# A change to a kernel

A Trainium2 kernel in raw Bass. Each change is traced through the code before it is run; then its result is given, and at the end why.

## The inputs

From the reference program:

~~~python
kernel_name = 'mk_adj_ffn_d1_adj_r2_495cfe'
_drawn_inputs = setup_inputs
def setup_inputs(seed: int=0):
    np.random.seed(seed)
    _w = jnp.asarray
    def _rec_inputs():
        import jax
        import jax.numpy as jnp
        _gk = jax.random.key(seed)
        x = 4.136e-05 + 0.9999 * jax.random.normal(jax.random.fold_in(_gk, 1), (2048, 256), jnp.float32)
        _a = jax.random.bernoulli(jax.random.fold_in(_gk, 2), 0.00195312, (2048, 2048))
        _a = jnp.logical_or(_a, jnp.swapaxes(_a, -1, -2))
        _af = _a.astype(jnp.float32)
        adj = _af
        return (x, adj)
    x, adj = _rec_inputs()
    def _L0_gnn_setup():
        import jax, jax.numpy as jnp
        import numpy as np
        N = 8192
        D_IN = 256
        D_OUT = 256
        AVG_DEG = 32.0
        key = jax.random.key(seed)
        k1, k2, k3, k4 = jax.random.split(key, 4)
        p = AVG_DEG / N
        adjacency = (jax.random.uniform(k1, (N, N)) < p).astype(jnp.float32)
        adjacency = jnp.maximum(adjacency, adjacency.T)
        node_degree = jnp.sum(adjacency, axis=1, keepdims=True) + 1.0
        x = jax.random.normal(k2, (N, D_IN), dtype=jnp.float32)
        W = jax.random.normal(k3, (D_IN, D_OUT), dtype=jnp.float32) * (1.0 / np.sqrt(D_IN))
        b = jax.random.normal(k4, (D_OUT,), dtype=jnp.float32) * 0.01
        return {'x': x, 'adjacency': adjacency, 'node_degree': node_degree, 'W': W, 'b': b}
    _L0_gnn_all = _L0_gnn_setup()
    _L0_gnn_in = {k: v for k, v in _L0_gnn_all.items() if k in ('W', 'b')}
    del _L0_gnn_all
    def _L0_ffn_setup():
        import jax, jax.numpy as jnp
        import numpy as np
        E = 8
        K = 1
        D = 256
        I = 1024
        B, T = (2, 1024)
        key = jax.random.key(seed)
        ks = jax.random.split(key, 7)
        s = 0.02
        x = jax.random.normal(ks[0], (B, T, D), jnp.float32)
        gate_w = jax.random.normal(ks[1], (E, D), jnp.float32) * s
        w1 = jax.random.normal(ks[2], (E, I, D), jnp.float32) * s
        w2 = jax.random.normal(ks[3], (E, D, I), jnp.float32) * s
        w3 = jax.random.normal(ks[4], (E, I, D), jnp.float32) * s
        sw1 = jax.random.normal(ks[5], (I, D), jnp.float32) * s
        sw2 = jax.random.normal(ks[6], (D, I), jnp.float32) * s
        return {'x': x, 'gate_w': gate_w, 'w1': w1, 'w2': w2, 'w3': w3, 'sw1': sw1, 'sw2': sw2}
    _L0_ffn_all = _L0_ffn_setup()
    _L0_ffn_in = {k: v for k, v in _L0_ffn_all.items() if k in ('gate_w', 'w1', 'w2', 'w3', 'sw1', 'sw2')}
    del _L0_ffn_all
    return {'x': x, 'adj': adj, 'L0_gnn_W': _L0_gnn_in['W'], 'L0_gnn_b': _L0_gnn_in['b'], 'L0_ffn_gate_w': _L0_ffn_in['gate_w'], 'L0_ffn_w1': _L0_ffn_in['w1'], 'L0_ffn_w2': _L0_ffn_in['w2'], 'L0_ffn_w3': _L0_ffn_in['w3'], 'L0_ffn_sw1': _L0_ffn_in['sw1'], 'L0_ffn_sw2': _L0_ffn_in['sw2']}
def setup_inputs(seed=0):
    import zlib
    import numpy as np
    out = dict(_drawn_inputs(seed))
    spreads = {}
    factors = {'L0_gnn_b': 8.0}
    for name, (base, spread) in spreads.items():
        noise = np.random.default_rng([zlib.crc32(name.encode()), seed]).standard_normal(out[name].shape)
        drawn = base * np.exp(spread * noise) if base else spread * noise
        out[name] = jnp.asarray(drawn.astype(out[name].dtype))
    for name, factor in factors.items():
        out[name] = (out[name] * factor).astype(out[name].dtype)
    return out
~~~

## The kernel

This version passes the check below. Parts that the changes do not touch are left out, as marked.

~~~python
# ... lines 1 to 4 stand in the diff
F32R = mybir.dt.float32r
BF16 = mybir.dt.bfloat16
I32 = mybir.dt.int32
U32 = mybir.dt.uint32
ALU = mybir.AluOpType
ACT = mybir.ActivationFunctionType
AX_X = mybir.AxisListType.X
P = 128
BANK = 512
EPS = 1e-5
def gnn_moe(nc, x_in, adj_t, w_in, b_in, gate_t, experts, sw1_t, sw2_t, out):
    N, D = out.shape
    E = gate_t.shape[1]
    I = sw1_t.shape[1]
    NT = N // P
    KD = D // P
    NI = I // P
    QT = BANK // P
    NQ = NT // QT
    CJ = 2
    NC = NT // CJ
    RAW = 4
    TURN = NT - 4
    AR = 4
    HALF = 2 * P
    NB = 2 * NQ * NI
    STEPS = NT + E - 1
# ... lines 32 to 48 left out
    def place(name, shape, dtype, at=None):
        n = size[dtype]
        for k in shape[1:]:
            n *= k
        n = (n + 31) // 32 * 32
        where = top if at is None else at
        t = nc.alloc_sbuf_tensor_at(name, shape, dtype, offset=where[0])
        where[0] += n
        assert where[0] <= nc.sbuf_usable_end, (name, where[0])
        return t
    resid = place("resid", [P, NT, D], F32)
    y_at = [top[0]]
    rows = place("rows", [P, NT, ROW], F32)
    norm = rows[:, :, 0:D]
    xfT_hi = place("xfT_hi", [P, 2, KD, BANK], F32R)
    xfT_lo = place("xfT_lo", [P, 2, KD, BANK], F32R)
    y_rows = place("y_rows", [P, STEPS, D], F32, y_at)
    assert y_at[0] <= top[0]
    gel = place("gel", [P, 2, HALF], F32)
    gel_hi = place("gel_hi", [P, 2, HALF], F32R)
    gel_lo = place("gel_lo", [P, 2, HALF], F32R)
    xs = place("xs", [P, XR, ROW], F32)
    pad_row = place("pad_row", [P, ROW], F32)
    xsT_hi = place("xsT_hi", [P, KD, P], F32R)
    xsT_lo = place("xsT_lo", [P, KD, P], F32R)
    ident = place("ident", [P, P], F32)
    ident_r = place("ident_r", [P, P], F32R)
    ones = place("ones", [P, P], BF16)
    before = place("before", [P, P], BF16)
    gate_r = place("gate_r", [P, KD, 2 * E], F32R)
    gate_out = place("gate_out", [P, BANK], F32)
    gate_raw = place("gate_raw", [P, KD, E], F32)
    e_less = place("e_less", [P, NT, E], F32)
    k128 = place("k128", [P, E, NT], F32)
    s_iota = place("s_iota", [P, STEPS, E], F32)
    upto = place("upto", [P, E, E], F32)
    eps = place("eps", [P, 1], F32)
    stats = place("stats", [P, QT, 6], F32)
# ... lines 87 to 92 stand in the diff
    logit = place("logit", [P, NT, E], F32)
    top1 = place("top1", [P, QT], F32)
    choice = place("choice", [P, QT], F32)
    hot = place("hot", [P, QT, E], F32)
    hot_b = place("hot_b", [P, NT, E], BF16)
    r_a = place("r_a", [P, QT, E], F32)
    rank_base = place("rank_base", [P, E], F32)
    first_row = place("first_row", [P, E], F32)
    counts = place("counts", [P, E], F32)
    gap = place("gap", [P, E], F32)
    weight = place("weight", [P, 3, QT], F32)
    tiles = place("tiles", [P, E], F32)
    ends = place("ends", [P, E], F32)
    r_e = place("r_e", [P, E, NT], F32)
    r_s = place("r_s", [P, STEPS, E], F32)
    pos_f = place("pos_f", [P, QT], F32)
    fill_row = place("fill_row", [P, E], I32)
    step_row = place("step_row", [P, STEPS], I32)
    step_at = place("step_at", [P, STEPS], F32)
    pos = place("pos", [P, NT], U32)
    step_f = place("step_f", [P, STEPS], F32)
    step_chunks = place("step_chunks", [P, STEPS], I32)
    step_i = place("step_i", [P, STEPS], I32)
    step_slot = place("step_slot", [P, STEPS], I32)
    end_i = place("end_i", [P, E], I32)
    table_use = place("table_use", [P, 1], F32)
    row_token = place("row_token", [P, STEPS], U32)
    sw_at = [top[0]]
    sw1_hi = place("sw1_hi", [P, KD, I], F32R)
    sw1_lo = place("sw1_lo", [P, KD, I], F32R)
    sw2_r = place("sw2_r", [P, NI, 2, D], F32R)
    sil = place("sil", [P, I], F32, sw_at)
    hid = place("hid", [P, I], F32, sw_at)
    hidT_hi = place("hidT_hi", [P, NI, P], F32R, sw_at)
    hidT_lo = place("hidT_lo", [P, NI, P], F32R, sw_at)
    eraw_more = place("eraw_more", [P, EC - ER, ECW], F32, sw_at)
    assert sw_at[0] <= top[0]
    eraw = place("eraw", [P, ER, ECW], F32)
    front = [top[0]]
    ering = place("ering", [P, 2, 2, WCOL], F32R)
    zz = place("zz", [P, NT, 2, D], F32R, front)
    araw = place("araw", [P, RAW, CJ, BANK], F32, front)
    a_hi = place("a_hi", [P, AR, BANK], F32R, front)
    a_lo = place("a_lo", [P, AR, BANK], F32R, front)
    sw1_raw = place("sw1_raw", [P, KD, I], F32, front)
    sw2_raw = place("sw2_raw", [P, NI, D], F32, front)
    w_raw = place("w_raw", [P, KD, D], F32, front)
    w_hi = place("w_hi", [P, KD, D], F32R, front)
    w_lo = place("w_lo", [P, KD, D], F32R, front)
    bias = place("bias", [P, D], F32, front)
    agg_at = [front[0]]
    xnT_hi = place("xnT_hi", [P, 2, KD, P], F32R, front)
    xnT_lo = place("xnT_lo", [P, 2, KD, P], F32R, front)
    agg = place("agg", [P, QT, D], F32, agg_at)
# ... lines 147 to 154 stand in the diff
    STORE_FROM = 3 * EC + ER
    with ExitStack() as ctx:
        bank = [ctx.enter_context(nc.psum_tensor(f"bank{i}", [P, BANK], F32)) for i in range(8)]
        def acc(q, it):
            return bank[(4 if q % 2 else 0) + it]
        def other(q):
            return 0 if q % 2 else 4
        def xf_bank(q, b):
            return bank[other(q + 1) + b]
        def gate_bank(q):
            return bank[4 if q == NQ - 1 else other(q + 1) + 2]
        def logit_in(q):
            return bank[(4, 0, 7, 5)[q]][:, 0:QT * 2 * E]
        def rank_in(q, first, n):
            at = QT * 2 * E + first
            return bank[(4, 0, 7, 5)[q]][:, at:at + n]
        def degree_in(q):
            return bank[other(q) + (3 if q > 0 else 1)][:, 0:QT]
        def up_bank(m):
            stage = min(m // (2 * NI), NQ - 2)
            return bank[(4 if m >= (2 * NQ - 1) * NI else other(stage + 1)) + m % 2]
        def shared_bank(hq, k):
            if hq % 2:
                return acc(min(hq // 2 + 1, NQ - 1), 2 + k)
            return bank[other(min(hq // 2, NQ - 2) + 1) + 2 + k]
        def sem(name):
            return ctx.enter_context(nc.semaphore(name))
# ... lines 182 to 190 left out
        dve_consts = sem("dve_consts")
# ... lines 192 to 196 left out
        var_ready = sem("var_ready")
# ... lines 198 to 206 left out
        z_copied = sem("z_copied")
        bias_added = sem("bias_added")
        adj_hi_ok = sem("adj_hi_ok")
        adj_lo_ok = sem("adj_lo_ok")
        adj_counted = sem("adj_counted")
        agg_tile = sem("agg_tile")
        agg_sum = sem("agg_sum")
        deg_ps = sem("deg_ps")
        dinv_ok = sem("dinv_ok")
        agg_copied = sem("agg_copied")
        agg_free = sem("agg_free")
        xfT_ps = sem("xfT_ps")
        xfT_hi_ok = sem("xfT_hi_ok")
        xfT_lo_ok = sem("xfT_lo_ok")
        gate_ps = sem("gate_ps")
        gate_copied = sem("gate_copied")
        logit_ps = sem("logit_ps")
        logit_ok = sem("logit_ok")
        sh_ps = sem("sh_ps")
        sh_gelu = sem("sh_gelu")
        sh_hi = sem("sh_hi")
        sh_lo = sem("sh_lo")
        sh_used = sem("sh_used")
        sh_free = sem("sh_free")
        hot_ok = sem("hot_ok")
        rank_ps = sem("rank_ps")
# ... lines 233 to 239 stand in the diff
        filled = sem("filled")
        ehi_first = [sem(f"ehi_first{h}") for h in range(3)]
        ehi_loaded = [sem(f"ehi_loaded{h}") for h in range(3)]
        eraw_loaded = [sem(f"eraw_loaded{s}") for s in range(EC)]
        elo_ok = sem("elo_ok")
        xs_loaded = [sem(f"xs_loaded{s}") for s in range(XR)]
        xsT_ps = sem("xsT_ps")
        xsT_hi_ok = sem("xsT_hi_ok")
        xsT_lo_ok = sem("xsT_lo_ok")
        up_ps = sem("up_ps")
        silu_ok = sem("silu_ok")
        hid_ok = sem("hid_ok")
        hidT_ps = sem("hidT_ps")
        hidT_hi_ok = sem("hidT_hi_ok")
        hidT_lo_ok = sem("hidT_lo_ok")
        steps_done = sem("steps_done")
        y_copied = sem("y_copied")
        y_ok = sem("y_ok")
        token_ok = sem("token_ok")
        x2_stored = sem("x2_stored")
        out_stored = sem("out_stored")
        def two_tiles(xfT, q, b):
            return xfT[:, q % 2, :, b * HALF:(b + 1) * HALF].rearrange("p k (t n) -> p t k n", t=2)
        def raw_at(e, c):
            slot = c % ER if isinstance(e, int) and e < 2 else c
            return slot, eraw[:, slot, :] if slot < ER else eraw_more[:, slot - ER, :]
# ... lines 266 to 284 left out
        def _(sp):
            def rows_of_x(first, last, loaded):
                sp.dma_start(resid[:, first:last, :], x_in[:, first:last, :]).then_inc(loaded, 16)
# ... lines 288 to 304 left out
            def rows_of_out(first, last):
                sp.dma_start(out[first * P:last * P, :].rearrange("(t p) d -> p t d", p=P), resid[:, first:last, :]
# ... lines 307 to 340 left out
        def _(pool):
# ... lines 342 to 370 left out
            def adj_lows(q, first, last):
                for j in range(first, last):
# ... lines 373 to 402 left out
                    h = EP.index(c * ECW)
                    if first:
                        pool.wait_ge(ehi_first[h], 16)
                    else:
                        pool.wait_ge(ehi_loaded[h], e * 16)
                raw_slot, raw = raw_at(e, c)
                pool.wait_ge(eraw_loaded[raw_slot], raws_loaded(e, c))
                pool.tensor_tensor(ering[:, slot, 1, c * ECW:(c + 1) * ECW], raw,
                                   ering[:, slot, 0, c * ECW:(c + 1) * ECW].bitcast(F32),
                                   ALU.subtract).then_inc(elo_ok, 1)
            def expert(e, slot, last=None, ahead=None, next_at=EC - 3):
                for c in range(EC):
                    static = isinstance(e, int)
                    if c == EC // 4 and last is not None:
                        pool.wait_ge(steps_done, last)
                        if static:
                            low(e, slot, c)
                        expert_high(e, slot, 2)
                        if static:
                            continue
                    if c == next_at and ahead is not None:
                        pool.wait_ge(xsT_ps, ahead)
                        if static:
                            low(e, slot, c)
                        expert_high(e + 1, 1 - slot, 0)
                        expert_high(e + 1, 1 - slot, 1)
# ... lines 429 to 434 stand in the diff
                    pool.indirect_dma_start(out=sorted_x,
                                            out_offset=bass.IndirectOffsetOnAxis(ap=pos[:, t:t + 1], axis=0),
                                            in_=rows[:, t, :], in_offset=None).then_inc(scattered, 16)
            first_lows()
            adj_lows(1, 0, AR)
            for q in range(1, NQ):
                adj_lows(q, AR, NT)
                if q >= 2:
# ... lines 443 to 448 stand in the diff
            shared_lows(LAST, 2)
            pool.wait_ge(agg_sum, NQ)
            pool.wait_ge(adj_counted, NQ * NT)
# ... lines 452 to 463 stand in the diff
                shared_lows(LAST + 18 + 2 * i, 2)
            pool.wait_ge(elo_ok, MORE)
            for c in range(MORE, EC):
                low(0, 0, c, True)
            pool.wait_ge(routed, 1)
            expert(1, 1, ahead=end_of(0), next_at=EC - 1)
            with pool.Fori(1, E // 2 - 1) as pair:
                for u in range(2):
                    expert(pair * 2 + u, u, end_of(pair * 2 + (u - 2)), ahead=end_of(pair * 2 + (u - 1)))
            expert(E - 2, 0, end_of(E - 4), ahead=end_of(E - 3))
            expert(E - 1, 1, end_of(E - 3))
            pool.wait_ge(x2_stored, 16 * (1 + NT // 2))
            for s in range(STEPS):
                pool.wait_ge(token_ok, s + 1)
                pool.wait_ge(y_ok, s + 1)
                pool.indirect_dma_start(out=out, out_offset=bass.IndirectOffsetOnAxis(ap=row_token[:, s:s + 1], axis=0),
                                        in_=y_rows[:, s, :], in_offset=None, bounds_check=NT * P - 1,
                                        oob_is_err=False, compute_op=ALU.add).then_inc(out_stored, 16)
        @block.scalar
        def _(act):
            act.dma_start(w_raw[:], w_in.rearrange("(k p) n -> p k n", p=P)).then_inc(w_loaded, 16)
            def load_table(function):
                act.activation(table_use[:], eps[:], function)
            def stds(k, first=0, last=QT):
                act.wait_ge(var_ready, QT * k + last)
                act.activation(std[:, first:last], mv[:, first:last, 1], ACT.Sqrt, bias=eps[:, 0:1]
                               ).then_inc(std_ready, 1)
            def scaled_rows(t, k):
                act.wait_ge(scale_ready, k)
                act.activation(norm[:, t, :], resid[:, t, :], ACT.Identity, bias=shift[:, t % QT:t % QT + 1],
                               scale=rstd[:, t % QT:t % QT + 1]).then_inc(ln_ready, 1)
# ... lines 495 to 510 left out
            act.wait_ge(dve_consts, 1)
            load_table(ACT.Sqrt)
            stds(0, 0, 1)
# ... lines 514 to 518 left out
            stds(0, 1, QT)
            act.wait_ge(consts, 1)
            act.activation(ident_r[:], ident[:], ACT.Copy).then_inc(split_hi, 1)
            xn_high(1)
            LATER = (6, 9)
            for t in range(NT):
                z_high(t)
                if t != 2 and t + 2 < NT:
                    xn_high(4 if t == 3 else t + 2)
                if t % QT == 1 and 1 < t // QT + 1 < NQ:
                    stds(t // QT + 1)
                adj_high(t % (RAW * CJ), t // (RAW * CJ) + 1, t - AR + 1 if t >= AR else None)
                if t == 1:
                    stds(1)
                if t == 3:
                    xn_high(5)
                if QT <= t + 3 < NT:
                    scaled_rows(t + 3, (t + 3) // QT)
                if t == LATER[0]:
                    act.dma_start(gate_raw[:], gate_t.rearrange("(k p) n -> p k n", p=P)).then_inc(gate_loaded, 16)
                    act.dma_start(sw1_raw[:], sw1_t.rearrange("(k p) n -> p k n", p=P)).then_inc(shared_loaded, 16)
                elif t == LATER[1]:
                    act.dma_start(sw2_raw[:], sw2_t.rearrange("(k p) n -> p k n", p=P)).then_inc(shared_loaded, 16)
            def adj_highs(q, first, last):
                for j in range(first, last):
                    n = q * NT + j
                    adj_high(n % (RAW * CJ), n // (RAW * CJ) + 1, n - AR + 1)
            def copy_sums(q):
# ... lines 547 to 555 stand in the diff
                    act.activation(two_tiles(xfT_hi, q, b),
                                   xf_bank(q, b)[:, :].rearrange("p (t k n) -> p t k n", t=2, k=KD),
                                   ACT.Copy).then_inc(xfT_hi_ok, 1)
            def shared_blocks(first, n):
                def one(u, m, early):
                    act.wait_ge(sh_ps, m + 1)
                    if not early:
                        act.wait_ge(sh_lo, m - 1)
                    act.activation(gel[:, u, :], up_bank(first + u)[:, 0:HALF], ACT.Gelu).then_inc(sh_gelu, 1)
                    act.wait_ge(sh_gelu, m + 1)
                    if not early:
                        act.wait_ge(sh_used, m - 1)
                    act.activation(gel_hi[:, u, :], gel[:, u, :], ACT.Copy).then_inc(sh_hi, 1)
                skip = 2 if first == 0 else 0
                for m in range(skip):
                    one(m, m, True)
                if n - skip == 2:
                    for u in range(2):
                        one(u, first + skip + u, False)
                else:
                    with act.Fori(0, (n - skip) // 2) as m:
                        for u in range(2):
                            one(u, m * 2 + (first + skip + u), False)
            def split_gate():
                act.wait_ge(gate_loaded, 16)
                act.activation(gate_r[:, :, 0:E], gate_raw[:], ACT.Copy).then_inc(split_hi, 1)
# ... lines 582 to 584 left out
                    act.wait_ge(agg_free, QT)
                if i >= 4:
                    act.wait_ge(sw_lo_ok, i - (3 if i < 6 else 1))
                raw = shared_piece(i, sw1_raw, sw2_raw)
                act.activation(piece_bank(i), raw, ACT.Copy)
                act.activation(shared_piece(i, sw1_hi, sw2_r[:, :, 0, :]), raw, ACT.Copy).then_inc(sw_hi_ok, 1)
            adj_highs(1, 0, AR)
            copy_sums(0)
            for q in range(1, NQ):
                if q == 1:
                    split_gate()
                for j in range(AR, NT - 1):
                    adj_highs(q, j, j + 1)
                    if q == 1 and AR + 2 <= j < AR + 10:
                        shared_piece_high(j - AR - 2)
                    if j == AR + 3:
                        stds(NQ + q - 1)
                    if AR + 4 <= j < AR + 6:
                        for i in range(2):
                            scaled_rows((q - 1) * QT + 2 * (j - AR - 4) + i, NQ + q - 1)
                xfT_highs(q - 1)
                adj_highs(q, TURN + AR - 1, NT)
                load_table(ACT.Gelu)
                copy_sums(q)
                if q == 1:
                    act.wait_ge(consts, 2)
# ... lines 611 to 629 stand in the diff
            def rows_high(n):
                act.wait_ge(xsT_ps, n)
                act.activation(xsT_hi[:], xsT_in(n - 1).rearrange("p (k n) -> p k n", k=KD), ACT.Copy
                               ).then_inc(xsT_hi_ok, 1)
            def silus(s):
                for h in range(IH):
                    act.wait_ge(up_ps, s * IH + (h + 1))
                    act.activation(sil[:, h * BANK:(h + 1) * BANK], bank[h][:, :], ACT.Silu).then_inc(silu_ok, 1)
            def y_copy(s):
                act.wait_ge(steps_done, s + 2)
                act.activation(y_rows[:, bass.ds(s, 1), :].rearrange("p a d -> p (a d)"), bank[6][:, 0:D],
                               ACT.Copy).then_inc(y_copied, 1)
            def hid_highs(s):
                for h in range(IH):
                    act.wait_ge(hidT_ps, s * IH + (h + 1))
                    act.activation(hidT_hi[:, h * 4:(h + 1) * 4, :],
                                   bank[4 + h][:, :].rearrange("p (k n) -> p k n", n=P), ACT.Copy
                                   ).then_inc(hidT_hi_ok, 1)
            def step(s, u):
                if not isinstance(s, int) or s + 2 < STEPS:
                    act.wait_ge(hid_ok, (s - 1) * IH)
                    load_rows(s + 2, (u + 2) % XR)
                silus(s)
                if not isinstance(s, int) or s + 1 < STEPS:
                    rows_high(s + 2)
                y_copy(s - 1)
                hid_highs(s)
            act.wait_ge(routed, 1)
            rows_high(1)
            shared_blocks(NB - 2, 2)
            load_table(ACT.Silu)
            silus(0)
            rows_high(2)
            hid_highs(0)
            with act.Fori(0, (STEPS - 3) // XR) as i:
                for u in range(XR):
                    step(i * XR + (1 + u), (1 + u) % XR)
            for s in range(STEPS - 2, STEPS):
                step(s, s % XR)
            y_copy(STEPS - 1)
        @block.vector
        def _(dve):
            selfs = [0]
            def chained(ins):
                selfs[0] += 1
                ins.then_inc(dve_self, 1)
# ... lines 676 to 681 stand in the diff
            def aggregates(first=0, last=QT):
                settle()
                for i in range(first, last):
                    dve.bn_aggr(mv[:, i, :], stats[:, i, :]).then_inc(var_ready, 1)
            def variances(tiles_of):
                statistics(tiles_of, 0, QT)
                aggregates()
            def normalize(k, tiles_of, first=0, last=QT):
# ... lines 690 to 695 stand in the diff
            def scales(k):
                dve.wait_ge(std_ready, k + 2)
                dve.wait_ge(ln_ready, k * QT)
                chained(dve.reciprocal(rstd[:], std[:]))
                settle()
                dve.scalar_tensor_tensor(shift[:], mv[:, :, 0], -1.0, rstd[:], ALU.mult, ALU.mult
                                         ).then_inc(scale_ready, 1)
            def group(q):
                return range(q * QT, (q + 1) * QT)
            def xn_low(t):
                dve.wait_ge(xnT_hi_ok, t + 1)
                dve.tensor_tensor(xnT_lo[:, t % 2], bank[4 + t % 2][:, 0:D].rearrange("p (k n) -> p k n", k=KD),
                                  xnT_hi[:, t % 2].bitcast(F32), ALU.subtract).then_inc(xnT_lo_ok, 1)
            def z_low(t):
                dve.wait_ge(z_hi_ok, t + 1)
                if t >= QT:
                    dve.wait_ge(z_copied, t + 1 - QT)
                dve.tensor_tensor(zz[:, t, 1, :], bank[6 + t % 2][:, 0:D], zz[:, t, 0, :].bitcast(F32),
                                  ALU.subtract).then_inc(z_ok, 1)
            def z_and_bias(t):
                if t == 0:
                    dve.wait_ge(bias_loaded, 16)
                dve.tensor_tensor(norm[:, t, :], bank[6 + t % 2][:, 0:D], bias[:], ALU.add).then_inc(bias_added, 1)
            def add_bias(q):
                dve.wait_ge(z_copied, q * QT)
                for t in group(q):
                    dve.tensor_tensor(norm[:, t, :], norm[:, t, :], bias[:], ALU.add).then_inc(bias_added, 1)
            def count_chunk(q, r, loads, n, first):
# ... lines 724 to 727 left out
                else:
                    dve.wait_ge(adj_counted, n * CJ)
                    dve.scalar_tensor_tensor(into, araw[:, r, :, :], 0.0, into, ALU.not_equal, ALU.add
                                             ).then_inc(adj_counted, CJ)
            dve.wait_ge(x_first, 16)
            statistics(group(0), 0, 1)
            aggregates(0, 1)
            normalize(0, group(0), 0, 1)
# ... lines 736 to 739 left out
            statistics(group(0), 1, 2)
            xn_low(0)
            statistics(group(0), 2, QT)
            aggregates(1, QT)
            normalize(0, group(0), 1, QT)
            xn_low(1)
            for t in range(NT):
# ... lines 747 to 754 left out
                if i == 0 and g < NQ:
# ... lines 756 to 758 left out
                    statistics(group(g), 0 if g == 1 else 2, QT)
# ... lines 760 to 762 left out
                elif i == QT - 1 and g + 1 < NQ:
                    dve.wait_ge(x_loaded[g + 1], 16)
                    statistics(group(g + 1), 0, 2)
# ... lines 766 to 774 left out
            def shared_pieces(first, last):
                for i in range(first, last):
# ... lines 777 to 780 left out
            def count_chunks(q, first, last):
                for c in range(first, last):
                    n = q * NC + c
                    count_chunk(q, c % RAW, n // RAW + 1, n, c == 0)
            def inverse_degree(q):
# ... lines 786 to 788 left out
                dve.reciprocal(dinv2[:], deg[:]).then_inc(dinv_ok, 1)
            def first_products(q):
                dve.wait_ge(dinv_ok, q + 1)
                dve.wait_ge(bias_added, (q + 1) * QT)
                for it, t in enumerate(group(q)):
                    dve.wait_ge(agg_copied, q * QT + it + 1)
                    low = acc(q, it)[:, D:2 * D]
                    chained(dve.scalar_tensor_tensor(low, low, dinv2[:, it:it + 1], norm[:, t, :], ALU.mult, ALU.add))
            def finish_gnn(q):
                settle()
                for it in range(QT):
                    low = acc(q, it)[:, D:2 * D]
                    chained(dve.scalar_tensor_tensor(low, agg[:, it, :], dinv2[:, it:it + 1], low,
                                                     ALU.mult, ALU.add))
                settle()
                for it, t in enumerate(group(q)):
                    dve.scalar_tensor_tensor(resid[:, t, :], acc(q, it)[:, D:2 * D], 0.0, resid[:, t, :],
                                             ALU.max, ALU.add).then_inc(agg_free, 1)
# ... lines 807 to 817 left out
            def logits(q):
# ... lines 819 to 824 left out
                dve.tensor_tensor(at, part(0), at, ALU.add).then_inc(logit_ok, 1)
            def add_shared(hq):
                dve.wait_ge(sh_used, (hq + 1) * NI)
                for k in range(2):
                    chained(dve.tensor_tensor(resid[:, hq * 2 + k, :], shared_bank(hq, k)[:, 0:D],
                                              resid[:, hq * 2 + k, :], ALU.add))
                settle()
                for k in range(2):
                    dve.tensor_tensor(resid[:, hq * 2 + k, :], shared_bank(hq, k)[:, D:2 * D],
                                      resid[:, hq * 2 + k, :], ALU.add).then_inc(sh_free, 1)
            def step(ins):
                chained(ins)
                settle()
            def over_e(ap):
                return ap.rearrange("p (t a) -> p t a", a=1).to_broadcast([P, QT, E])
            def per_e(ap, n):
                return ap.rearrange("p (a e) -> p a e", a=1).to_broadcast([P, n, E])
            def choose(q):
                at = logit[:, q * QT:(q + 1) * QT, :]
                less = e_less[:, 0:QT, :]
                dve.wait_ge(logit_ok, q + 1)
                step(dve.tensor_reduce(top1[:], at, AX_X, ALU.max))
                step(dve.tensor_tensor(hot[:], at, over_e(top1[:]), ALU.is_equal))
                step(dve.tensor_tensor(r_a[:], hot[:], less, ALU.mult))
                step(dve.tensor_reduce(choice[:], r_a[:], AX_X, ALU.min))
                step(dve.tensor_tensor(hot[:], less, over_e(choice[:]), ALU.is_equal))
                dve.tensor_copy(hot_b[:, q * QT:(q + 1) * QT, :], hot[:]).then_inc(hot_ok, 1)
                dve.tensor_tensor(weight[:, 0, :], top1[:], top1[:], ALU.subtract).then_inc(z_top_ok, 1)
            def read_ranks(q):
                dve.wait_ge(rank_ps, q + 1)
                step(dve.tensor_tensor(r_a[:], rank_in(q, 0, QT * E).rearrange("p (t e) -> p t e", e=E),
                                       per_e(rank_base[:], QT), ALU.add))
                dve.tensor_tensor(rank_base[:], rank_in(q, QT * E, E), rank_base[:], ALU.add).then_inc(rank_read, 1)
            def place_rows(q):
# ... lines 859 to 869 stand in the diff
            count_chunks(1, 0, 2)
            inverse_degree(0)
            first_products(0)
            finish_gnn(0)
            dve.wait_ge(consts, 11)
            for q in range(1, NQ):
                if q > 1:
                    count_chunks(q, 0, 2)
                    dve.wait_ge(ln_ready, NT + (q - 1) * QT)
                variances(group(q - 1))
                count_chunks(q, 2, 3)
                if q == 1:
                    shared_pieces(0, 1)
                scales(NQ + q - 1)
                if q == 1:
                    shared_pieces(1, 3)
                else:
                    add_bias(q)
                count_chunks(q, 3, RAW)
                if q == 1:
                    shared_pieces(3, 5)
                count_chunks(q, RAW, RAW + 1)
                if q == 1:
                    shared_pieces(5, 7)
                count_chunks(q, RAW + 1, NC - 2)
                if q == 1:
                    shared_pieces(7, 8)
                    split_gate()
                xfT_lows(q - 1)
                if q == 1:
                    add_bias(q)
                count_chunks(q, NC - 2, NC)
                copy_gate(q - 1)
                inverse_degree(q)
                first_products(q)
                finish_gnn(q)
# ... lines 906 to 911 stand in the diff
                    read_ranks(q - 1)
                    place_rows(q - 1)
# ... lines 914 to 920 stand in the diff
            def low_chunk(c):
                if c * ECW in EP:
                    dve.wait_ge(ehi_first[EP.index(c * ECW)], 16)
                dve.wait_ge(eraw_loaded[c % ER], (c // ER + 1) * 16)
                dve.tensor_tensor(ering[:, 0, 1, c * ECW:(c + 1) * ECW], eraw[:, c % ER, :],
                                  ering[:, 0, 0, c * ECW:(c + 1) * ECW].bitcast(F32),
                                  ALU.subtract).then_inc(elo_ok, 1)
            for c in range(EARLY):
                low_chunk(c)
            copy_gate(NQ - 1)
            logits(NQ - 1)
            choose(NQ - 1)
            add_shared(2 * (NQ - 2))
            read_ranks(NQ - 1)
            place_rows(NQ - 1)
            settle()
            dve.tensor_copy(fill_row[:], rank_base[:]).then_inc(counted, 1)
            step(dve.tensor_tensor(counts[:], rank_base[:], first_row[:], ALU.subtract))
            step(dve.tensor_tensor(r_e[:], counts[:].rearrange("p (e a) -> p e a", a=1).to_broadcast([P, E, NT]),
                                   k128[:], ALU.is_gt))
            step(dve.tensor_reduce(tiles[:], r_e[:], AX_X, ALU.add))
            step(dve.tensor_scalar(tiles[:], tiles[:], 1.0, None, ALU.max))
            step(dve.tensor_tensor(r_e[:, :, 0:E], per_e(tiles[:], E), upto[:], ALU.mult))
            step(dve.tensor_reduce(ends[:], r_e[:, :, 0:E], AX_X, ALU.add))
            step(dve.tensor_tensor(r_s[:], per_e(ends[:], STEPS), s_iota[:], ALU.is_le))
            step(dve.tensor_reduce(step_f[:], r_s[:], AX_X, ALU.add))
            step(dve.tensor_scalar(step_i[:], step_f[:], float(E - 1), None, ALU.min))
            step(dve.tensor_scalar(step_slot[:], step_i[:], 1, None, ALU.bitwise_and))
            step(dve.tensor_scalar(step_f[:], step_f[:], float(E - 1), float(EC), ALU.min, ALU.mult))
            step(dve.tensor_scalar(step_chunks[:], step_f[:], float(EUP), None, ALU.add))
            step(dve.tensor_scalar(end_i[:], ends[:], 1.0, None, ALU.add))
            step(dve.tensor_scalar(gap[:], tiles[:], float(-P), float(REGION), ALU.mult, ALU.add))
            step(dve.tensor_tensor(r_s[:], r_s[:], per_e(gap[:], STEPS), ALU.mult))
            step(dve.tensor_reduce(step_f[:], r_s[:], AX_X, ALU.add))
            step(dve.tensor_tensor(step_f[:], step_f[:], step_at[:], ALU.add))
# ... lines 956 to 964 left out
            dve.wait_ge(sh_used, LAST + DVE_AT)
            for m in range(LAST + DVE_AT, NB):
# ... lines 967 to 971 left out
                if m == LAST + DVE_AT:
                    add_shared(2 * NQ - 2)
            def hids(s, u):
                for h in range(IH):
                    dve.wait_ge(silu_ok, s * IH + (h + 1))
                    dve.scalar_tensor_tensor(hid[:, h * BANK:(h + 1) * BANK], bank[2 + h][:, :],
                                             xs[:, u, D + 1:D + 2],
                                             sil[:, h * BANK:(h + 1) * BANK], ALU.mult, ALU.mult
# ... lines 980 to 987 left out
            def y_add(s):
                dve.wait_ge(y_copied, s + 1)
                y = y_rows[:, bass.ds(s, 1), :].rearrange("p a d -> p (a d)")
                dve.tensor_tensor(y, bank[6][:, D:2 * D], y, ALU.add).then_inc(y_ok, 1)
# ... lines 992 to 1008 left out
        def _(pe):
# ... lines 1010 to 1129 left out
            def shared_up(m):
                hq, ib = m // NI, m % NI
# ... lines 1132 to 1134 left out
                if m == (2 * NQ - 1) * NI:
# ... lines 1136 to 1144 left out
            def shared_down(m):
                hq, ib = m // NI, m % NI
# ... lines 1147 to 1157 left out
                for k in range(2):
                    pe.matmul(shared_bank(hq, k)[:, :], gel_hi[:, m % 2, k * P:(k + 1) * P],
                              sw2_r[:, ib, :, :].rearrange("p h d -> p (h d)"), start=ib == 0, stop=False)
                    ins = pe.matmul(shared_bank(hq, k)[:, 0:D], gel_lo[:, m % 2, k * P:(k + 1) * P],
                                    sw2_r[:, ib, 0, :], start=False, stop=ib == NI - 1)
# ... lines 1163 to 1185 left out
            for q in range(1, NQ):
# ... lines 1187 to 1191 left out
                if q < NQ - 1:
                    shared((q - 1) * 2 * NI, 2 * NI, {6: lambda: gate_back(q - 1), EARLY_RANKS_AT: lambda: ranks(q - 1)})
            shared(LAST, 4 * NI, {6: lambda: gate_back(NQ - 2), THIRD_RANKS_AT: lambda: ranks(NQ - 2),
                                  XF_AT: lambda: xf_transposes(NQ - 1), GATE_AT: lambda: gate(NQ - 1), GATE_AT + 1: lambda: gate_back(NQ - 1),
                                  RANKS_AT: lambda: ranks(NQ - 1), 4 * NI - 1: lambda: rows_transpose(0, 0, 1)}, False)
# ... lines 1197 to 1215 left out
            def hid_transposes(s):
                for h in range(IH):
# ... lines 1218 to 1220 left out
                    for k in range(NI // IH):
# ... lines 1222 to 1224 left out
            def down(s):
# ... lines 1226 to 1230 left out
                for k in range(NI):
                    if k % (NI // IH) == 0:
                        pe.wait_ge(hidT_lo_ok, s * IH + (k // (NI // IH) + 1))
                    w2 = ering[:, bass.ds(slot, 1), :, W2AT + k * D:W2AT + (k + 1) * D].rearrange("p a h n -> p (a h) n")
                    pe.matmul(bank[6][:, :], hidT_hi[:, k, :], w2, start=k == 0, stop=False)
                    ins = pe.matmul(bank[6][:, 0:D], hidT_lo[:, k, :],
                                    ering[:, bass.ds(slot, 1), 0, W2AT + k * D:W2AT + (k + 1) * D].rearrange(
                                        "p a n -> p (a n)"),
                                    start=False, stop=k == NI - 1)
# ... lines 1240 to 1264 left out
def kernel(x, adj, L0_gnn_W, L0_gnn_b, L0_ffn_gate_w, L0_ffn_w1, L0_ffn_w2, L0_ffn_w3, L0_ffn_sw1, L0_ffn_sw2):
    import numpy as np
    import concourse.bacc as bacc
    from concourse.bass_utils import run_bass_kernel_spmd
# ... lines 1269 to 1292 left out
~~~

## The check

Each version is built for the chip and then run in the instruction-level simulator with its race detector on. The run must end, and the outputs must be finite and agree with the reference within bounds. A version can fail by a data race, a semaphore race, a deadlock, NaN or inf, wrong values, a read of memory that it has not written, or a refusal by the build. The simulator fills memory that was never written with NaN and refuses most reads of bytes that still belong to an earlier tile.

## Change 1, to the kernel above

~~~diff
--- before.py
+++ after.py
@@ -1,4 +1,5 @@
 from contextlib import ExitStack
+import math
 import concourse.bass as bass
 from concourse import mybir
 F32 = mybir.dt.float32
@@ -87,6 +88,8 @@
     mv = place("mv", [P, QT, 2], F32)
     rstd = place("rstd", [P, QT], F32)
     std = place("std", [P, QT], F32)
+    e_base = place("e_base", [P, QT], F32)
+    minus_half = place("minus_half", [P, QT], F32)
     shift = place("shift", [P, QT], F32)
     deg = place("deg", [P, QT], F32)
     dinv2 = place("dinv2", [P, QT], F32)
@@ -147,8 +150,7 @@
     count = place("count", [P, 2, CJ, BANK], BF16, front)
     assert front[0] <= top[0], (front[0], top[0])
     LAST = (NQ - 2) * 2 * NI
-    EARLY_RANKS_AT, STD_AT, THIRD_RANKS_AT, XF_AT, GATE_AT, RANKS_AT = 9, 8, 9, 10, 13, 16
-    LATE_TANH_AT = 16
+    EARLY_RANKS_AT, THIRD_RANKS_AT, XF_AT, GATE_AT, RANKS_AT = 9, 8, 9, 12, 15
     DVE_AT = 26
     EARLY, MORE = 4, 8
     FIRST_ROWS = 3
@@ -233,7 +235,9 @@
         rank_read = sem("rank_read")
         routed = sem("routed")
         z_top_ok = sem("z_top_ok")
-        tanh_ok = sem("tanh_ok")
+        exp_ok = sem("exp_ok")
+        var_eps = sem("var_eps")
+        last_rstd = sem("last_rstd")
         pos_ok = sem("pos_ok")
         counted = sem("counted")
         scattered = sem("scattered")
@@ -429,6 +433,9 @@
                         if static:
                             continue
                     low(e, slot, c)
+            def exp_of_z(q):
+                pool.wait_ge(z_top_ok, q + 1)
+                pool.tensor_tensor(weight[:, 2, :], e_base[:], weight[:, 0, :], ALU.pow).then_inc(exp_ok, 1)
             def scatter(q, first, last):
                 pool.wait_ge(pos_ok, q + 1)
                 for t in range(q * QT + first, q * QT + last):
@@ -443,6 +450,7 @@
                     scatter(q - 2, 0, QT)
                 if q < NQ - 1:
                     shared_lows((q - 1) * 2 * NI, NI)
+                    exp_of_z(q - 1)
                     for j in range(AR):
                         adj_lows(q + 1, j, j + 1)
                         shared_lows((q - 1) * 2 * NI + NI + j * NI // AR, NI // AR)
@@ -452,12 +460,18 @@
             for h in range(3):
                 expert_high(0, 0, h, ehi_first)
                 shared_lows(LAST + 2 + 2 * h, 2)
+                if h == 1:
+                    pool.wait_ge(var_eps, 1)
+                    pool.tensor_tensor(rstd[:], std[:], minus_half[:], ALU.pow).then_inc(last_rstd, 1)
+            exp_of_z(NQ - 2)
             shared_lows(LAST + 8, 2)
             pool.wait_ge(ln_ready, 2 * NT)
             for h in range(3):
                 expert_high(1, 1, h)
             for i in range(QT):
                 scatter(2, i, i + 1)
+                if i == QT - 1:
+                    exp_of_z(NQ - 1)
                 shared_lows(LAST + 10 + 2 * i, 2)
             for i in range(QT):
                 scatter(3, i, i + 1)
@@ -547,9 +561,6 @@
                 act.wait_ge(agg_sum, q + 1)
                 for it in range(QT):
                     act.activation(agg[:, it, :], acc(q, it)[:, 0:D], ACT.Copy).then_inc(agg_copied, 1)
-            def tanh_of_z(q):
-                act.wait_ge(z_top_ok, q + 1)
-                act.activation(weight[:, 1, :], weight[:, 0, :], ACT.Tanh, scale=0.5).then_inc(tanh_ok, 1)
             def xfT_highs(q):
                 for b in range(2):
                     act.wait_ge(xfT_ps, 2 * q + b + 1)
@@ -611,19 +622,12 @@
                     act.dma_start(sorted_x[SPARE:SPARE + P, :], pad_row[:]).then_inc(filled, 16)
                 if q < NQ - 1:
                     shared_blocks((q - 1) * 2 * NI, NI)
-                    tanh_of_z(q - 1)
                     for j in range(AR):
                         adj_highs(q + 1, j, j + 1)
                         shared_blocks((q - 1) * 2 * NI + NI + j * NI // AR, NI // AR)
-            shared_blocks(LAST, STD_AT)
-            stds(2 * NQ - 1)
-            tanh_of_z(NQ - 2)
-            shared_blocks(LAST + STD_AT, XF_AT - STD_AT)
+            shared_blocks(LAST, XF_AT + 1)
             xfT_highs(NQ - 1)
-            shared_blocks(LAST + XF_AT, LATE_TANH_AT - XF_AT)
-            tanh_of_z(NQ - 1)
-            shared_blocks(LAST + LATE_TANH_AT, 3 * NI - LATE_TANH_AT)
-            shared_blocks(LAST + 3 * NI, NI - 2)
+            shared_blocks(LAST + XF_AT + 1, 4 * NI - 2 - XF_AT - 1)
             def load_rows(s, u):
                 row = act.value_load(step_row[0:1, bass.ds(s, 1)], min_val=0, max_val=SPARE)
                 act.dma_start(xs[:, u, :], sorted_x[bass.ds(row, P), :]).then_inc(xs_loaded[u], 16)
@@ -676,6 +680,8 @@
             def settle():
                 dve.wait_ge(dve_self, selfs[0])
             dve.memset(eps[:], EPS).then_inc(dve_consts, 1)
+            dve.memset(e_base[:], math.e).then_inc(dve_consts, 1)
+            dve.memset(minus_half[:], -0.5).then_inc(dve_consts, 1)
             def statistics(tiles_of, first, last):
                 for i in range(first, last):
                     chained(dve.bn_stats(stats[:, i, :], resid[:, tiles_of[i], :]))
@@ -690,6 +696,8 @@
                 dve.wait_ge(std_ready, k + 2 if k > 0 else 1 if first == 0 else 2)
                 chained(dve.reciprocal(rstd[:, first:last], std[:, first:last]))
                 settle()
+                rows_of(tiles_of, first, last)
+            def rows_of(tiles_of, first, last):
                 for i, t in list(enumerate(tiles_of))[first:last]:
                     dve.tensor_scalar(norm[:, t, :], resid[:, t, :], mv[:, i, 0:1], rstd[:, i:i + 1],
                                       ALU.subtract, ALU.mult).then_inc(ln_ready, 1)
@@ -859,11 +867,7 @@
                 dve.wait_ge(rank_read, q + 1)
                 step(dve.tensor_tensor(r_a[:], r_a[:], hot[:], ALU.mult))
                 chained(dve.tensor_reduce(pos_f[:], r_a[:], AX_X, ALU.add))
-                dve.wait_ge(tanh_ok, q + 1)
-                step(dve.tensor_scalar(weight[:, 2, :], weight[:, 1, :], -1.0, 1.0, ALU.mult, ALU.add))
-                step(dve.reciprocal(weight[:, 2, :], weight[:, 2, :]))
-                step(dve.scalar_tensor_tensor(weight[:, 2, :], weight[:, 1, :], 1.0, weight[:, 2, :],
-                                              ALU.add, ALU.mult))
+                dve.wait_ge(exp_ok, q + 1)
                 step(dve.reciprocal(weight[:, 1, :], weight[:, 2, :]))
                 step(dve.tensor_tensor(rows[:, q * QT:(q + 1) * QT, D + 1], weight[:, 1, :], weight[:, 2, :], ALU.mult))
                 dve.tensor_copy(pos[:, q * QT:(q + 1) * QT], pos_f[:]).then_inc(pos_ok, 1)
@@ -906,6 +910,8 @@
                 if q == NQ - 1:
                     dve.wait_ge(ln_ready, NT + q * QT)
                     variances(group(q))
+                    dve.wait_ge(var_ready, 2 * NT)
+                    dve.tensor_scalar(std[:], mv[:, :, 1], EPS, None, ALU.add).then_inc(var_eps, 1)
                 logits(q - 1)
                 if q < NQ - 1:
                     choose(q - 1)
@@ -914,7 +920,8 @@
                     add_shared(2 * (q - 1))
                     add_shared(2 * (q - 1) + 1)
             choose(NQ - 2)
-            normalize(2 * NQ - 1, group(NQ - 1))
+            dve.wait_ge(last_rstd, 1)
+            rows_of(group(NQ - 1), 0, QT)
             read_ranks(NQ - 2)
             place_rows(NQ - 2)
             xfT_lows(NQ - 1)
~~~

### Trace

1. The hunks in order.
   - `import math`.
   - New SBUF tiles `e_base` and `minus_half`, each `[P, QT]` F32.
   - Hook constants: third ranks 9→8, XF 10→9, GATE 13→12, RANKS 16→15. `STD_AT` and `LATE_TANH_AT` go.
   - Semaphores: `tanh_ok` out; `exp_ok`, `var_eps`, `last_rstd` in.
   - Pool: `exp_of_z(q)` writes `weight[:, 2]`, called once for each q; one `pow` from `std` into `rstd` at h == 1.
   - ACT: `tanh_of_z` and `stds(2 * NQ - 1)` go; the last shared blocks are regrouped.
   - DVE: two more memsets; `rows_of` is split from `normalize`; `place_rows` waits `exp_ok`; `std = var + EPS` is new; the last group waits `last_rstd`.

2. Sizes. N=2048, D=256, E=8, I=1024 give NT=16, NI=8, QT=4, NQ=4, LAST=32, NB=64. The tiles add 2 × 32 bytes per partition, and `place` asserts the limit. The total cannot be formed from the printed lines, and the growth is small. Semaphores grow by two net.

3. Is `ALU.pow` legal on Pool? Both calls are `tensor_tensor` with FP32 SBUF operands of equal shape `[P, 4]`, with no PSUM. The Trainium skill (GPSIMD Engine Reference) bars PSUM for this engine and says nothing against this operation; it does not list `pow`. The operand side is legal. The operation itself stays a small open risk.

4. Who writes the constants? `dve.memset(e_base[:], math.e)` and `dve.memset(minus_half[:], -0.5)` sit at the head of the DVE stream. Pool does not wait on `dve_consts`. It waits `z_top_ok >= 1` or `var_eps >= 1`, both raised by much later DVE instructions. The Trainium skill's VectorE page says a next op does not start until the pipe empties, but warns that this DRAIN is not a data-visibility fence for a same-engine read. Here the reader is Pool, behind a completion increment of an instruction hundreds later in a strict FIFO, with many `settle()` waits between. The memsets are ordered before the reads.

5. Can `act.wait_ge(dve_consts, 1)` be met by the wrong increment? `eps` is still the first memset. The two new increments come later on the same engine, so a count of 1 is the one from `eps`. Printed code has no wait for an exact higher count. Closed.

6. `var_ready`. Eight groups of four give 32 = `2 * NT`. The DVE wait before `tensor_scalar(std, mv[:, :, 1], EPS, ...)` is therefore met exactly when the last aggregate is written. That orders the same-engine read of `mv`, and later those in `rows_of`.

7. Reuse of `std` and `rstd`. The last earlier ACT write of `std` is `stds(6)`, and `scales(6)` waits `std_ready >= 8`. Its reciprocal, which reads `std`, is chained and settled. ACT reads `rstd` in `scaled_rows` for group 2; DVE waits `ln_ready >= NT + 3 * QT` = 28, that is 16 + 12, before `variances(group(3))`. Then come `var_eps`, the Pool write, `last_rstd` and the DVE read. The removed `stds(7)` was the other writer of `std`, and the wait for it went with `normalize(7)`. No access is unordered.

8. Values. `(var + EPS) ** -0.5` equals 1/sqrt(var + EPS). For the gate weight, the old chain formed (1+t)/(1-t) with t = tanh(z/2), which is e^z; now it is e to the power z directly. As printed z is `top1 - top1` = 0, so both give 1. The following reciprocal and multiply are kept and settled. `place_rows` formerly settled `pos_f` in the first removed `step`; now `step(dve.reciprocal(...))` settles on all of `selfs[0]`, that reduce included, before `pos_f[:]` is read. Closed.

9. Reuse of `weight`. Pool's `exp_of_z(q)` reads `weight[:, 0]`; `choose(q+1)` rewrites it only after `place_rows(q)` waited `exp_ok >= q + 1`. Pool rewrites `weight[:, 2]` after `z_top_ok >= q + 2`, raised after `place_rows(q)` had settled its reads. For q=2 the DVE order is `choose(2)`, `rows_of`, `read_ranks(2)`, `place_rows(2)`, ..., `choose(3)`, so it holds there too.

10. Deadlock, early stages. For q=1 Pool does `shared_lows(0, 8)` and then waits `z_top_ok >= 1`. DVE's `choose(0)` needs the logits from the PE hook at 6, which needs only lows below 8. For q=2 the lows are 16 to 23, again past hook 6. ACT used to wait at this same point for the same count. `scatter(0)` comes later, after `place_rows(0)` can run.

11. Deadlock, last stage, first half. Pool has done lows 32 and 33, then 34, 35 (h=0) and 36, 37 (h=1), when it waits `var_eps`. DVE raises that directly after `finish_gnn(3)` and `variances`, before `logits(2)`, and needs aggregates and `ln_ready` only. After lows 38 and 39, `exp_of_z(2)` waits `z_top_ok >= 3`, from hook 6 (block 38) through `logits(2)` and `choose(2)`. Neither wait needs a low at or beyond 40. Then lows 40 and 41 run and Pool waits `ln_ready >= 32`, filled by `rows_of`, which needs only `last_rstd`, already raised.

12. Moved hooks and ACT. The keys are 6, 8, 9, 12, 13, 15 and 31, all distinct. ACT runs `shared_blocks(32, 10)`, then `xfT_highs(3)`, then `shared_blocks(42, 20)`: 32 + 30 = 62 = NB - 2, joining `shared_blocks(NB - 2, 2)`. Both starts and lengths are even, so `gel[:, u]` keeps parity. Block 41 needs `sh_lo >= 40`, and lows through 39 precede Pool's exp wait. The xf transposes at 9 precede any need for gelu 42, so ACT's `xfT_ps` wait can be met.

13. Does gate at 12 close a circle? It needs `xfT_highs` (after block 41) and `xfT_lows(3)` (after `place_rows(2)`, with `exp_ok` 3 already raised). Reaching 12 or 13 needs lows 40 and 41, done before `ln_ready`, and 42 onward behind `scatter(2)`, which needs `pos_ok` 3. Then Pool holds at i == 3 with lows through 47 done. `z_top_ok` 4 comes from hook 13, below 47, so it is met. Ranks at 15 also sit below 48, and `place_rows(3)` then finds `exp_ok` 4.

14. PSUM. `rank_in(2)` and `logit_in(2)` use bank 7, which shared quarter 5 (blocks 40 to 47, banks 6 and 7) takes next. Moving ranks from 9 to 8 puts that write earlier relative to the quarter's first down. `xf_bank(3)` is banks 4 and 5, while `up_bank` for 32 to 55 is 0 and 1 and the shared banks are 2, 3, 6, 7, so XF at 9 meets no new neighbour. The PE waits inside `shared_down` and `ranks` are left out and unchanged. Ranks at 8 needs `hot_ok` 3, which follows hook 6.

15. Weighing. No ordering, count or value fault was found. The riskiest new access is Pool's write of `rstd` at h == 1, closed by `dve.wait_ge(ln_ready, NT + q * QT)` ahead of `var_eps` and by `dve.wait_ge(last_rstd, 1)` after it. What remains is the acceptance of `pow` on Pool and the unseen PE waits around the shifted hooks. The forecast is a pass.

Verdict before the run: it passes the check (chance of passing: 82 in 100).

### Result

The version failed with a data race.

~~~text
PsumBankConflict: PSUM bank conflict (core 0): PE WRITE(bank1) and the earlier Activation READ(bank1) both use PSUM bank 1, partitions 0-31, and nothing orders them: the earlier instruction is Activation instruction #316 and engine PE is only synchronized with Activation instructions through #315.
Prior Instruction I-2004 : ACT Activation wait:S[sh_lo]>=R[Activation_tmp_2001] out=[dt.float32@gel_54_set+256:[[512, 128], [1, 256]]] in=[dt.float32@bank1_set:[[512, 128], [1, 256]], 0, 1, 0] func=ActivationFunctionType.Gelu  update:S[sh_gelu]++1
Current Instruction I-4997 :  PE Matmult wait:S[xs_loaded0]>=16 out=[dt.float32@bank1_set:[[512, 128], [1, 128]]] in=[dt.float32@ident_61_set:[[128, 128], [1, 128]], dt.float32@xs_57_set:[[1032, 128], [1, 128]]] start_tensor_calc=True stop_tensor_calc=True is_transpose=True tile_size=(128, 128) tile_position=(0, 0) 
~~~

## Trying a fix

The message has the PE transpose of `xs` into bank 1 unordered after Activation #316, a Gelu from bank 1 into `gel` offset 256, so `u` = 1. `shared_blocks` fixes its bank at build time by `up_bank(first + u)`; the `Fori` changes only the counts. The change's call `shared_blocks(LAST + XF_AT + 1, 4 * NI - 2 - XF_AT - 1)` is one loop over blocks 42 to 61. `up_bank` turns from banks 0 and 1 to 4 and 5 at block (2 * 4 - 1) * 8 = 56, so blocks 56 to 61 read banks 0 and 1, while PE counts on 4 and 5; #316 is likely one of 57, 59 and 61. Step 12 checked only counts and parity. A repair must split the loop at 56, as the removed lines did. A wait would leave wrong values. The other calls cross no such turn.

~~~diff
--- before.py
+++ after.py
@@ -628,5 +628,6 @@
             shared_blocks(LAST, XF_AT + 1)
             xfT_highs(NQ - 1)
-            shared_blocks(LAST + XF_AT + 1, 4 * NI - 2 - XF_AT - 1)
+            shared_blocks(LAST + XF_AT + 1, 3 * NI - XF_AT - 1)
+            shared_blocks(LAST + 3 * NI, NI - 2)
             def load_rows(s, u):
                 row = act.value_load(step_row[0:1, bass.ds(s, 1)], min_val=0, max_val=SPARE)
~~~

The loops now cover 42 to 55 (14 blocks, banks 0 and 1) and 56 to 61 (6 blocks, banks 4 and 5), and then 62 and 63 follow as before. Lengths are even, parity and semaphore counts stay, and no space is added. The last read of bank 1 is again block 55, well before the transpose. What could still show is a fault behind the moved hooks, whose PE waits are left out; the run had likely passed them already. Chance of passing: 90 in 100.

The patched version passed the check.

The run confirms that ending one loop after block 55 and starting the next at block 56 cures the fault, with no wait added and the rest of the change kept. That the PE writes blocks 56 to 61 to banks 4 and 5 is read from `up_bank`; the matmuls of `shared_up` are left out. The patched version was not run on a chip. The earlier hooks pass with it, though no run tested them alone. The cause says "Step 12 checked only counts and parity"; it also argued the order of the lows and the `xfT_ps` wait.

## Why change 1 failed

What decides the case comes from the code: an operand that Python works out while the loop is built is the same on every trip, so the blocks that one `Fori` of `shared_blocks` covers must share a pair of banks. Before the change, the call that ended at `3 * NI` and the one that began at `LAST + 3 * NI` kept to this.

A chip would be harmed: six blocks take Gelu of banks that the code does not assign to them, and the Trainium skill's PSUM page says an overlapping PE write and ScalarE read of one bank and quadrant raises an error (not run).

The trace in hindsight. The forecast of a pass was wrong. Step 12's sum "32 + 30 = 62" and its parity hold, but they do not show that the regrouped calls are sound. It took for granted that a merged loop reads the same banks as the calls it replaces.

Step 14 even stated that "`up_bank` for 32 to 55 is 0 and 1", but never asked what the loop reads from 56 on. The removed pair of calls, split at `3 * NI`, was the hint.

Step 15's "No ordering, count or value fault was found" falls with it: the wrong banks are also a value fault, though the bank conflict was reported first.

Step 3's open risk is settled for the build and the simulator only: `pow` on Pool stands in the patched version, which passed. So do the earlier hooks, the other risk that step 15 left open.

To carry over. When loop calls are merged or regrouped, list every operand chosen at build time from the call's first index. Check that each trip of the merged range would choose the same operand for its place in the unroll, especially across a threshold such as the one in `up_bank`.
